# A change to a kernel

A Trainium2 kernel in raw Bass. Each change is traced through the code before it is run; then its result is given, and at the end why.

## The inputs

From the reference program:

~~~python
kernel_name = 'mk_gnn_ffn_d1_gnn_r8_32ab7c'
~~~

The reference program's inputs, by name, type and shape:

~~~text
x: float32 [12500, 256]
src: int32 [212500]
dst: int32 [212500]
L0_gnn_W_layer: float32 [256, 256]
L0_gnn_b_layer: float32 [256]
L0_gnn_w_a1: float32 [1, 256]
L0_gnn_b_a1: float32 [1]
L0_gnn_w_a2: float32 [1, 256]
L0_gnn_b_a2: float32 [1]
L0_ffn_W_gat: float32 [256, 16]
L0_ffn_att_src: float32 [4, 4]
L0_ffn_att_dst: float32 [4, 4]
L0_ffn_b_gat: float32 [16]
L0_ffn_ln_gamma: float32 [16]
L0_ffn_ln_beta: float32 [16]
L0_ffn_W1: float32 [4, 256, 512]
L0_ffn_b1: float32 [4, 512]
L0_ffn_W2: float32 [4, 512, 256]
L0_ffn_b2: float32 [4, 256]
L0_ffn_edge_index: int32 [2, 131072]
~~~

## The kernel

This version passes the check below. Parts that the changes do not touch are left out, as marked.

~~~python
from contextlib import ExitStack, contextmanager
import numpy as np
import concourse.bass as bass
from concourse import mybir
FP32 = mybir.dt.float32
I32 = mybir.dt.int32
BF16 = mybir.dt.bfloat16
ALU = mybir.AluOpType
ACT = mybir.ActivationFunctionType
AX = mybir.AxisListType
P = 128
NODES = 12500
D = 256
TILES = -(-NODES // P)
PADDED = TILES * P
LAST = NODES - (TILES - 1) * P
W = 2048
# ... lines 18 to 20 left out
HE = HEADS * EXPERTS
# ... lines 22 to 25 left out
LOW = (1 << 14) - 1
PAD_ROW = PADDED - 1
GW_IN = 24
# ... lines 29 to 34 left out
        self.cols = 16 * -(-self.tiles // 16)
# ... lines 36 to 38 left out
GNN = Graph(212500)
GATE_EDGES = 131072
GATE_TILES = -(-(GATE_EDGES + NODES) // P)
GC = 66
GATE_CHUNKS = GATE_TILES // GC
assert GATE_CHUNKS * GC == GATE_TILES
BATCH = 6
BATCHES = GC // BATCH
CH = 20
# ... lines 48 to 56 left out
HALF = W // 2
SEVEN = 7
X_RING = 6
MIX_RING = 9
# ... lines 61 to 67 stand in the diff
POINTS = len(SORT_AT)
class Tally:
    def __init__(self, sem, start=0):
        self.sem, self.base, self.local = sem, start, 0
        self.made = 0
    def add(self, ins, k=1):
        ins.then_inc(self.sem, k)
        return self.pass_by(k)
    def pass_by(self, k=1):
        self.local += k
        self.made += k
        return self.n
    @property
    def n(self):
        return self.base + self.local
# ... lines 83 to 108 left out
def sort_asks():
    at, n = [], 59
# ... lines 111 to 134 left out
LATE = -(-MIX_FROM // EXPERTS)
# ... lines 136 to 150 left out
def program(nc, a, out, consts):
    ctx = ExitStack()
    with ctx:
        def sb(name, shape, dt=FP32):
            return ctx.enter_context(nc.sbuf_tensor(name, shape, dt))
        def sem(name):
            return ctx.enter_context(nc.semaphore(name))
        def dram(name, shape, dt=FP32):
            return nc.dram_tensor(name, shape, dt, kind="Internal").ap()
        h_table = dram("h_table", (2 * PADDED, ROW))
        step_blocks = dram("step_blocks", (GNN.q // P, P), I32)
        x1_rows = dram("x1_rows", (TILES // SEVEN, P, SEVEN * D))
        xT_tiles = dram("xT_tiles", (TILES // SEVEN, P, SEVEN * D))
        gate_table = dram("gate_table", (PADDED, GW_IN))
        y_rows = dram("y_rows", (GROUPS, P, EXPERTS * 2 * D))
        MEM = sb("MEM", [P, 30720 + 17552])
        R1, WK = MEM[:, 0:30720], MEM[:, 30720:]
        FK = sb("FK", [P, 1280])
        FI = sb("FI", [P, 1280])
        sort_bufs = [WK[:, 1920 + i * W:1920 + (i + 1) * W] for i in range(2)]
        spare = WK[:, 6016:7040]
        XR = R1[:, 0:TILES * D].rearrange("p (t d) -> p t d", d=D)
        ACC = R1[:, 0:TILES * ROW].rearrange("p (t d) -> p t d", d=ROW)
# ... lines 174 to 180 stand in the diff
        ident, iota_row = sb("ident", [P, P]), sb("iota_row", [P, P])
        signs, part_id = sb("signs", [P, 8]), sb("part_id", [P, 1])
        stat = sb("stat", [P, TILES, 2])
        rstd, shift = sb("rstd", [P, TILES]), sb("shift", [P, TILES])
# ... lines 185 to 192 left out
        block_row = sb("block_row", [1, 2, C], I32)
# ... lines 194 to 196 left out
        ps = ctx.enter_context(nc.psum_tensor("ps", [P, 8 * 512], FP32))
# ... lines 198 to 214 left out
        filled, keys_in = sem("filled"), sem("keys_in")
        dve_done, to_turn, turned = sem("dve_done"), sem("to_turn"), sem("turned")
# ... lines 217 to 219 left out
        xn_ready, xn_turned, xT_ready = sem("xn_ready"), sem("xn_turned"), sem("xT_ready")
        lin_ready, lin_copied = sem("lin_ready"), sem("lin_copied")
        rows_out = [sem(f"rows_out{s}") for s in range(2)]
        idx_ready, gate_idx_ready = sem("idx_ready"), sem("gate_idx_ready")
# ... lines 224 to 229 stand in the diff
        resets_turned, resets_kept = sem("resets_turned"), sem("resets_kept")
        lasts_ready, lasts_turned, chain_ready = sem("lasts_ready"), sem("lasts_turned"), sem("chain_ready")
        chain_turned, falls_ready, weights_turned = sem("chain_turned"), sem("falls_ready"), sem("weights_turned")
        apart, edge_rows, ones_set = sem("apart"), sem("edge_rows"), sem("ones_set")
# ... lines 234 to 269 left out
        NP2 = TILES // 2
# ... lines 271 to 288 left out
        early_idx = WK[:, 5504:5504 + GATE_TILES]
# ... lines 290 to 302 left out
        GACC = R1[0:3 * CH, take(PADDED + P)]
# ... lines 304 to 347 left out
        def _(sp):
# ... lines 349 to 351 left out
            sp.wait_ge(filled, 4)
            def load_keys(rows, cols, parts):
                n = rows.shape[0] // parts
                r, c = (sort_bufs[i].bitcast(I32) for i in range(2))
                sp.dma_start(r[0:parts, 0:n], rows.rearrange("(p c) -> p c", p=parts)).then_inc(keys_in, 16)
                sp.dma_start(c[0:parts, 0:n], cols.rearrange("(p c) -> p c", p=parts)).then_inc(keys_in, 16)
                sp.dma_start(r[0:HEADER_PARTS, n:n + HEADERS], consts["headers"]).then_inc(keys_in, 16)
            load_keys(a["src"], a["dst"], HEADER_PARTS)
            sp.dma_start(w_nat, a["W_layer"].rearrange("(k p) d -> p k d", p=P)).then_inc(w_in, 16)
            for i, name in enumerate(("w_a2", "w_a1")):
                sp.dma_start(wa[:, :, i], a[name][0, :].rearrange("(k p) -> p k", p=P),
                         allow_slow_non_contiguous=True).then_inc(w_in, 16)
            sp.dma_start(bcol[:, :, 0], a["b_layer"].rearrange("(k p) -> p k", p=P),
                         allow_slow_non_contiguous=True).then_inc(w_in, 16)
# ... lines 366 to 373 left out
            def rows(table, width, base, pair):
                for s in range(2):
                    sp.wait_ge(lin_copied, base + pair * 2 + s + 1)
                    sp.dma_start(table[bass.ds((pair * 2 + s) * P, P), :], lin[s][:, 0:width]).then_inc(rows_out[s], 16)
                    if table is h_table:
                        sp.dma_start(table[bass.ds((pair * 2 + s) * P + PADDED, P), :],
# ... lines 380 to 399 stand in the diff
            def load_x(g):
                s = g % X_RING
                if g >= X_RING:
                    sp.wait_ge(x1_out[s], 16 * (g // X_RING))
# ... lines 404 to 431 left out
            sp.dma_start(b1_cols[:, :], a["b1"].rearrange("e f -> (e f)").rearrange("(c p) -> p c", p=P),
                         allow_slow_non_contiguous=True).then_inc(weights_in, 16)
# ... lines 434 to 490 left out
        def _(pool):
            r, c = (sort_bufs[i].bitcast(I32) for i in range(2))
            pool.memset(r, PAD_ROW).then_inc(filled, 1)
            pool.memset(c, 0).then_inc(filled, 1)
            pool.memset(XR[:, TILES - 1, :], 0.0).then_inc(filled, 2)
            pool.wait_ge(w_in, 16 * 7)
            pool.tensor_copy(bcol[:, :, 1:3], bcol[:, :, 0:1].broadcast_to([P, 2, 2])).then_inc(bias_spread, 1)
            for s in range(2):
                pool.wait_ge(rows_out[s], 32 * NP2)
            pool.wait_ge(idx_ready, 1)
            for c in range(CHUNKS):
                if c == 2:
# ... lines 503 to 513 stand in the diff
                                            bass.IndirectOffsetOnAxis(ap=GI.bitcast(I32)[:, q:q + 1], axis=0)
                                            ).then_inc(rows_landed[c % 2], 16)
            pool.wait_ge(xT7_out[0], 16 * 4)
            pool.wait_ge(gate_idx_ready, 1)
            pool.wait_ge(table_out, 16 * SEVENS)
            for c in range(GATE_CHUNKS):
                if c >= GATE_RING:
                    pool.wait_ge(parts_ready, c - GATE_RING + 1)
                for j in range(GC):
                    q = c * GC + j
                    pool.indirect_dma_start(GR[:, c % GATE_RING, j, :], None, gate_table,
                                            bass.IndirectOffsetOnAxis(ap=FI.bitcast(I32)[:, q:q + 1], axis=0)
                                            ).then_inc(gate_landed[c % GATE_RING], 16)
            for i, g in enumerate(finish_order()):
                rows, signal = (x1in[g % MIX_RING], fin_out[g % MIX_RING]) if g < LATE else (x1_late[g - LATE], late_out)
                pool.wait_ge(fin_ready, 2 * (i + 1))
                if g < GROUPS - 1:
                    pool.dma_start(out[2 * g * P:2 * (g + 1) * P, :].rearrange("(t p) d -> p t d", p=P), rows).then_inc(signal, 16)
                else:
                    pool.dma_start(out[(TILES - 2) * P:(TILES - 1) * P, :], rows[:, 0, :]).then_inc(signal, 16)
                    pool.dma_start(out[(TILES - 1) * P:, :], rows[0:LAST, 1, :]).then_inc(signal, 16)
# ... lines 535 to 538 left out
        def _(act):
            for k in range(4):
                act.wait_ge(prep_turned, 4)
                act.copy(proj[:, k % 2, (k // 2) * P:(k // 2 + 1) * P], ps[:, 2048 + k * P:2048 + (k + 1) * P]).then_inc(prep_copied, 1)
            act.wait_ge(prep_turned, 5)
            for kd in range(2):
                act.copy(proj[:, kd, D:D + 2], ps[:, 2560 + 2 * kd:2562 + 2 * kd]).then_inc(prep_copied, 1)
            act.copy(bias_row[:, D:D + 2], ps[0:3, 3072:3074]).then_inc(prep_copied, 1)
# ... lines 547 to 556 left out
            def keep_xT(t, s, first=False):
# ... lines 558 to 560 left out
                act.copy(xT[s], psT[s]).then_inc(xT_ready, 1)
            def keep_lin(t, s, i=None):
# ... lines 563 to 565 left out
                act.copy(lin[s], psL[s]).then_inc(lin_copied, 1)
# ... lines 567 to 569 left out
            with act.Fori(1, NP2 - 1) as i:
                for s in range(2):
                    norm_x(2 * i + 2 + s, s)
                    keep_xT(2 * i + 1 + s, 1 - s)
                    keep_lin(2 * i + s, s, i)
# ... lines 575 to 581 stand in the diff
                c, j = divmod(q, C)
                if j == 0:
                    act.wait_ge(edge_rows, c + 1)
                if q >= HOTS:
                    act.wait_ge(summed, q - HOTS + 1)
                act.activation(hot[:, q % HOTS, :], iota_row[:, :], ACT.Abs,
                               bias=neg_rows[:, c % 2, j:j + 1]).then_inc(apart, 1)
            act.wait_ge(marks_made, 1)
# ... lines 590 to 592 left out
            for c in range(CHUNKS):
                p = c % 2
                act.wait_ge(scores_turned, c + 1)
                act.activation(rings[p][:, :, D], ones_col.broadcast_to([P, C]), ACT.Identity).then_inc(ones_set, 1)
# ... lines 597 to 599 left out
                act.copy(weights[:, p, 0, :], ps_weights[:, 0:C]).then_inc(weights_kept, 1)
# ... lines 601 to 615 left out
            for g in range(SEVENS + 3):
                if g < SEVENS:
                    part = slice(g * SEVEN, (g + 1) * SEVEN)
                    act.wait_ge(moments_ready, g + 1)
                    act.activation(rstd[:, part], stat[:, part, 1], ACT.Sqrt, bias=eps[:, :]).then_inc(deviations, 1)
                if 2 <= g < SEVENS + 2:
                    for b in range(4):
                        part = slice(512 * b, min(512 * b + 512, SEVEN * D))
                        act.wait_ge(norm_turned, 4 * (g - 2) + b + 1)
                        act.copy(turned7[g - 2][:, part], ps[:, part]).then_inc(xT7_ready, 1)
# ... lines 626 to 631 left out
                if g >= 3:
                    act.wait_ge(table_summed, g - 2)
                    act.copy(table7[g - 3], ps7[(g - 3) % 2]).then_inc(table_ready, 1)
# ... lines 635 to 643 left out
            def gate_step(c, k):
                if k == 1:
                    act.wait_ge(edge_scores_turned, c + 1)
                    act.copy(gVM[:, 0, :, 1:P + 1], ps_src).then_inc(sources_kept, 1)
                if k == 4:
# ... lines 649 to 651 left out
                    act.copy(GR[:, c % GATE_RING, :, HE:CH], ps_shares.rearrange("p h t -> p t h")).then_inc(shares_kept, 1)
                if 5 <= k < 5 + BATCHES:
                    plain_hots(c, k - 5)
            def plain_hots(c, b):
                made = c * BATCHES + b
                at = c * GC + b * BATCH
# ... lines 658 to 660 left out
                for j in range(BATCH):
                    act.activation(off_rows[:, j, :], iota_row[:, :], ACT.Abs, scale=-1.0,
                                   bias=rel[:, at + j:at + j + 1]).then_inc(off_made, 1)
# ... lines 664 to 679 left out
        def _(dve):
            done, ask = Tally(dve_done), Tally(to_turn)
            def link(ins, tally=None):
                tally = tally or done
                dve.wait_ge(tally.sem, tally.add(ins))
            back = Tally(turned)
            def answer(n=1):
                dve.wait_ge(turned, back.pass_by(n))
            dve.memset(eps[:, :], EPS).then_inc(dve_done, 1)
            dve.memset(ones_row[:, :], 1.0).then_inc(dve_done, 1)
# ... lines 690 to 705 left out
            def scales(part, signal):
                link(dve.reciprocal(rstd[:, part], rstd[:, part]))
                dve.scalar_tensor_tensor(shift[:, part], stat[:, part, 0], -1.0, rstd[:, part], ALU.mult, ALU.mult).then_inc(signal, 1)
            def node_statistics():
# ... lines 710 to 716 left out
                dve.wait_ge(dve_done, done.n)
                statistics(bn)
                dve.engine_nop().then_inc(stat_ready, 1)
# ... lines 720 to 733 left out
            def sort_units(g, after_seven=None):
# ... lines 735 to 751 left out
                def directed_stage(j, k):
# ... lines 753 to 755 left out
                    for d in range(2):
# ... lines 757 to 759 left out
                        if d:
                            dve.wait_ge(dve_done, done.n)
# ... lines 762 to 776 left out
                for k in range(12, 19):
# ... lines 778 to 791 left out
                    for mm in range(m - 1, -1, -1):
                        yield from stage(mm, None if mm else ask)
                    answer(2)
                    o = sort_bufs[1 - cur[0]]
# ... lines 796 to 798 left out
                    yield
                    link(dve.tensor_tensor(o[:, 1024:2048], ps[:, 0:1024], spare, ALU.max))
                    cur[0] = 1 - cur[0]
                    yield
# ... lines 803 to 836 stand in the diff
                k_int = keys.bitcast(I32)
                e0, e1, e2 = (scratch[:, i * n:(i + 1) * n].bitcast(I32) for i in range(3))
                link(dve.tensor_scalar(e0, k_int, LOW, None, ALU.bitwise_and))
                yield
                link(dve.tensor_scalar(e1, k_int, 14, LOW, ALU.logical_shift_right, ALU.bitwise_and))
                yield
                link(dve.tensor_scalar(e2, e0, 0, None, ALU.is_equal))
                yield
                link(dve.tensor_scalar(e1, e1, 1 + own, None, ALU.add))
                yield
                link(dve.tensor_tensor(e1, e1, e2, ALU.mult))
                yield
# ... lines 849 to 879 stand in the diff
                dve.wait_ge(keys_in, 80)
                link(dve.tensor_scalar(c, c, 1, None, ALU.add))
                yield
                link(dve.tensor_scalar(r, r, 14, TAG, ALU.logical_shift_left, ALU.bitwise_or))
                yield
                link(dve.tensor_tensor(r, r, c, ALU.bitwise_or))
                yield
                def both(width):
                    return sort_bufs[cur[0]][:, 0:width], sort_bufs[1 - cur[0]][:, 0:width]
                def stage(j, width, tally=None):
                    (lo, hi), (olo, ohi) = (halves(v, j) for v in both(width))
                    done.add(dve.tensor_tensor(olo, lo, hi, ALU.min))
                    if width == W:
# ... lines 893 to 896 left out
                def directed_stage(j, k):
# ... lines 898 to 903 left out
                    dve.wait_ge(dve_done, done.n)
                    cur[0] = 1 - cur[0]
                    yield
                def flip(i, tally=None):
                    old, new = both(HALF)
# ... lines 909 to 911 left out
                def cross(m, width, tally):
                    half = width // 2
                    for h in range(2):
                        answer()
                        part = slice(h * half, (h + 1) * half)
# ... lines 917 to 931 left out
                for m in range(7):
# ... lines 933 to 938 left out
                    new = both(HALF)[1]
# ... lines 940 to 947 left out
                old, new = both(W)
# ... lines 949 to 963 left out
                new = both(W)[1].rearrange("p (h b n) -> p h b n", h=2, b=2)
                link(dve.tensor_copy(sv, turned_keys[:, :, 1, :]))
                yield
                done.add(dve.tensor_tensor(new[:, :, 0, :], turned_keys[:, :, 0, :], sv, ALU.min))
                yield
                link(dve.tensor_tensor(new[:, :, 1, :], turned_keys[:, :, 0, :], sv, ALU.max))
                cur[0] = 1 - cur[0]
                yield
                for j in range(8, -1, -1):
                    yield from stage(j, W, None if j else ask)
                answer(2)
                n = (GATE_TILES - HALF + 7) // 8
                done.add(dve.tensor_copy(FK[:, 0:HALF].rearrange("p (q c) -> p c q", c=8),
                                         ps[:, 0:HALF].rearrange("p (c q) -> p c q", c=8)))
                link(dve.tensor_copy(FK[:, HALF:HALF + 8 * n].rearrange("p (q c) -> p c q", c=8),
                                     ps[:, HALF:W].rearrange("p (c q) -> p c q", c=8)[:, :, 0:n]))
                yield
                yield from index_units(FK[:, 0:GATE_TILES], GATE_TILES, 0, early_idx, WK[:, 1920:],
                                       lambda ins: link(ins, Tally(early_idx_ready)))
                yield
                dve.wait_ge(gate_w_in, 48)
                for w in range(2):
                    link(dve.tensor_tensor(att_prod[:, :, :], gate_w[:, :, 0:HE], att[:, w:w + 1, :].broadcast_to([P, 2, HE]), ALU.mult))
                    link(dve.tensor_reduce(gate_w[:, :, HE + 4 * w:HE + 4 * w + 4],
                                           att_prod[:, :, :].rearrange("p k (h e) -> p k h e", e=EXPERTS), AX.X, ALU.add))
                dve.engine_nop().then_inc(gate_w_ready, 1)
                yield
            units = gate_units()
            def marks(c):
                dve.wait_ge(marks_turned, c + 1)
                done.add(dve.tensor_scalar(brought[:, 2:3], ps_marks[:, 0:1], -1.0, None, ALU.add))
                link(dve.tensor_scalar(EB[:, 1:P + 1], ps_marks, 0.5, BIG, ALU.subtract, ALU.mult), taken)
                dve.tensor_tensor_scan(FSB[:, 1:P + 1], EB[:, 1:P + 1], EB[:, 1:P + 1], BIG, ALU.min,
                                       ALU.min).then_inc(firsts_ready, 1)
            def weights_of(c):
# ... lines 999 to 1015 left out
                dve.wait_ge(dve_done, done.n)
# ... lines 1017 to 1029 left out
                dve.tensor_scalar(MF[:, edges], iota_row[0:C, :], brought[:, 2:3], fall, ALU.is_equal,
                                  ALU.mult).then_inc(falls_ready, 1)
            def add_chunk(c):
# ... lines 1033 to 1035 left out
                for first, n in ((0, 15), (15, C - 15)):
                    _, blocks = nc.values_load_multi_w_load_instructions(
                        block_row[0:1, p, first:first + n],
                        engines=[mybir.EngineType.DVE], min_val=0, max_val=TILES - 1,
                        skip_runtime_bounds_check_because="the blocks are masked and clamped to 0..TILES - 1")
                    for j in range(first, first + n):
                        q = c * C + j
                        if j in SORT_AT:
                            next(units, None)
                        dve.wait_ge(summed, q + 1)
                        target = R1[:, bass.ds(blocks[j - first] * ROW, ROW)]
# ... lines 1047 to 1052 stand in the diff
            marks(0)
            for c in range(CHUNKS):
                weights_of(c)
                add_chunk(c)
                if c < CHUNKS - 1:
                    marks(c + 1)
            for _ in units:
                pass
            dve.wait_ge(added, GNN.steps)
            link(dve.tensor_scalar(rden, ACC[:, :, D], 1e-30, None, ALU.max))
            link(dve.reciprocal(rden, rden))
            def residual(g):
# ... lines 1065 to 1072 left out
                dve.wait_ge(dve_done, done.n)
# ... lines 1074 to 1076 left out
                dve.wait_ge(dve_done, done.n)
                statistics(bn1, slice(SEVEN * g, SEVEN * g + SEVEN))
                dve.engine_nop().then_inc(moments_ready, 1)
# ... lines 1080 to 1082 left out
            for g in range(SEVENS):
                residual(g)
                if g == 0:
                    dve.tensor_copy(FI[:, 0:GATE_TILES].bitcast(I32), early_idx.bitcast(I32)).then_inc(gate_idx_ready, 1)
# ... lines 1087 to 1089 left out
            keys, tmp = FK.bitcast(I32)[:, 0:GATE_TILES], WK[:, 14336:14336 + GATE_TILES].bitcast(I32)
# ... lines 1091 to 1106 left out
            dve.engine_nop().then_inc(flags_taken, 1)
            dve.wait_ge(weights_in, 16 * 5)
            def y_copy(n):
# ... lines 1110 to 1112 left out
                dve.tensor_tensor(ystage[:, n % 4],
                                  ps[:, 2048 + n % 2 * 512:2560 + n % 2 * 512].rearrange("p (t d) -> p t d", t=2),
                                  b2_all[:, n % 4:n % 4 + 1, :].broadcast_to([P, 2, D]), ALU.add).then_inc(y_copied, 1)
            def columns(c, first, n):
                _, at = nc.values_load_multi_w_load_instructions(
# ... lines 1118 to 1120 left out
            def gate_step(c, k):
# ... lines 1122 to 1126 left out
                if k == 0:
# ... lines 1128 to 1136 left out
                    dve.wait_ge(dve_done, done.n)
# ... lines 1138 to 1197 left out
                if 6 <= k < 6 + BATCHES:
                    b = k - 6
                    first = c * GC + b * BATCH
                    at = columns(c, b * BATCH, BATCH)
# ... lines 1202 to 1267 left out
            def mix(g):
# ... lines 1269 to 1271 left out
                for e in range(EXPERTS):
                    for z in range(2):
                        if e:
                            dve.wait_ge(dve_done, before[z])
# ... lines 1276 to 1283 left out
            def late_mix(n):
                g, e = divmod(n, EXPERTS)
                rows = x1_late[g - LATE]
# ... lines 1287 to 1289 left out
                for z in range(2):
                    if e:
                        dve.wait_ge(dve_done, last_of[z])
                    at = 2048 + n % 2 * 512 + z * D
# ... lines 1294 to 1299 left out
                dve.wait_ge(dve_done, done.n)
                if e == EXPERTS - 1:
                    dve.wait_ge(fin_ready, fins.n)
                dve.engine_nop().then_inc(y_copied, 1)
# ... lines 1304 to 1320 left out
        def _(pe):
            asked = Tally(to_turn)
            def asked_for():
                pe.wait_ge(to_turn, asked.pass_by())
            pe.wait_ge(consts_in, 64)
            pe.wait_ge(w_in, 16 * 7)
            pe.wait_ge(dve_done, 3)
            for k in range(4):
                kd, kn = k % 2, k // 2
                pe.transpose(ps[:, 2048 + k * P:2048 + (k + 1) * P], w_nat[:, kn, kd * P:(kd + 1) * P],
                             ident[:, :]).then_inc(prep_turned, 1)
# ... lines 1332 to 1336 left out
            for kn in range(2):
                ins = pe.matmul(ps[0:3, 3072:3074], bcol[:, kn, :], wa[:, kn, :], start=kn == 0, stop=kn == 1)
            ins.then_inc(prep_turned, 1)
            pe.wait_ge(proj_ready, 1)
            def turn_x(t, s, first=False):
                pe.wait_ge(xn_ready, t + 1)
                if not first:
                    pe.wait_ge(xT_ready, t - 1)
                for k in range(2):
                    ins = pe.transpose(psT[s][:, k * P:(k + 1) * P], xn[s][:, k * P:(k + 1) * P], ident[:, :])
                ins.then_inc(xn_turned, 1)
            def project_x(t, s, first=False):
                pe.wait_ge(xT_ready, t + 1)
                if not first:
                    pe.wait_ge(lin_copied, t - 1)
                for k in range(2):
                    pe.matmul(psL[s], xT[s][:, k * P:(k + 1) * P], proj[:, k, :], start=k == 0, stop=False)
                pe.matmul(psL[s], ones_bf[:, :], bias_parts, start=False, stop=True).then_inc(lin_ready, 1)
            def project_pairs(first, last):
                for i in range(first, last):
                    for s in range(2):
                        turn_x(2 * i + 1 + s, 1 - s)
                        project_x(2 * i + s, s)
            turn_x(0, 0, True); turn_x(1, 1, True)
            project_x(0, 0, True); turn_x(2, 0); project_x(1, 1, True)
            with pe.Fori(1, PAIRS_FIRST) as i:
                for s in range(2):
                    turn_x(2 * i + 1 + s, 1 - s)
                    project_x(2 * i + s, s)
            def sort_turn(c, n=16):
                asked_for()
                for i in range(n):
                    ins = pe.transpose(ps[:, i * P:(i + 1) * P], sort_bufs[c][:, i * P:(i + 1) * P], ident[:, :])
                    if i in (n // 2 - 1, n - 1):
# ... lines 1371 to 1386 stand in the diff
                if unit in gate_turns:
                    sort_turn(*gate_turns[unit])
# ... lines 1389 to 1394 stand in the diff
            turn_marks(0)
            for c in range(CHUNKS):
                p = c % 2
                pe.wait_ge(firsts_ready, c + 1)
                pe.transpose(ps_resets, FSB[:, P:P + 1].broadcast_to([C, 2]), ident[0:C, 0:C]).then_inc(resets_turned, 1)
                pe.wait_ge(resets_kept, c + 1)
                pe.wait_ge(rows_landed[p], 16 * C * (c // 2 + 1))
                pe.transpose(ps_scores, rings[p][:, :, D], ident[:, :]).then_inc(scores_turned, 1)
                pe.wait_ge(lasts_ready, c + 1)
                pe.transpose(ps_lasts, FT[:, 390:650].rearrange("p (v n) -> p n v", v=2)[:, P, :],
                             ident[0:C, 0:C]).then_inc(lasts_turned, 1)
                pe.wait_ge(chain_ready, c + 1)
                pe.transpose(ps_chain, chain[:, p, 0:C], ident[0:2, 0:2]).then_inc(chain_turned, 1)
                pe.wait_ge(exp_done, c + 1)
                pe.transpose(ps_weights[:, 0:C], EX[:, 1:P + 1], ident[0:C, 0:C]).then_inc(weights_turned, 1)
                pe.wait_ge(weights_kept, 2 * c + 2)
                pe.wait_ge(falls_ready, c + 1)
                pe.transpose(ps_weights[:, C:2 * C], MF[:, 1:P + 1], ident[0:C, 0:C]).then_inc(falls_turned, 1)
                for j in range(C):
# ... lines 1414 to 1417 left out
                    at = 2048 + q % BANKS * 512
# ... lines 1419 to 1426 left out
            pe.wait_ge(added, GNN.steps)
            def turn_seven(g):
                for z in range(SEVEN):
# ... lines 1430 to 1432 left out
                    for k in range(2):
                        part = slice(z * D + k * P, z * D + (k + 1) * P)
                        ins = pe.transpose(ps[:, part], turned7[g][:, part], ident[:, :])
                    if z % 2 or z == SEVEN - 1:
                        ins.then_inc(norm_turned, 1)
            def project_seven(g):
# ... lines 1439 to 1441 left out
                for z in range(SEVEN):
                    for k in range(2):
                        ins = pe.matmul(ps7[g % 2][:, z * GW_IN:(z + 1) * GW_IN],
                                        turned7[g][:, z * D + k * P:z * D + (k + 1) * P], gate_w[:, k, :],
                                        start=k == 0, stop=k == 1)
                ins.then_inc(table_summed, 1)
# ... lines 1448 to 1454 left out
            def hidden(n):
# ... lines 1456 to 1458 left out
                for f in range(4):
                    if n >= 2:
                        pe.wait_ge(gelu_done, (n - 2) * 4 + (f | 1) + 1)
                    for k in range(2):
                        ins = pe.matmul(ps[:, (n % 2) * 1024 + f * 256:(n % 2) * 1024 + (f + 1) * 256],
                                        w1[:, k, e * HID + f * P:e * HID + (f + 1) * P],
                                        xe[:, g % 2, :, k, :], start=k == 0, stop=k == 1)
                    ins.then_inc(hid_ready, 1)
            def outputs(n):
# ... lines 1468 to 1470 left out
                at = 2048 + n % 2 * 512
                for t in range(2):
                    late = n >= LATE * EXPERTS
                    for f in range(4):
                        ins = pe.matmul(ps[:, at + t * 256:at + (t + 1) * 256],
                                        hidT[:, n % 2, f, t * P:(t + 1) * P], w2[:, 4 * (n % 4) + f, :],
                                        start=f == 0, stop=f == 3 and not late)
                    if late:
                        ins = pe.matmul(ps[:, at + t * 256:at + (t + 1) * 256], ones_row[:, :], b2_all[0:1, n % 4, :],
                                        start=False, stop=True)
                ins.then_inc(y_ready, 1)
            def gate_step(c, k):
# ... lines 1483 to 1489 left out
                if k == 1:
# ... lines 1491 to 1494 left out
                    for h in range(HEADS):
                        ins = pe.transpose(ps_dst[:, h, :], chunk[:, :, HE + 4 + h], ident[:, :])
                    ins.then_inc(edge_scores_turned, 1)
                if k == 2:
# ... lines 1499 to 1501 left out
                    pe.transpose(ps_heads, gVM[:, 1, :, 0], ident[0:GC, 0:GC]).then_inc(ends_turned, 1)
# ... lines 1503 to 1506 left out
                if k == 4:
                    pe.wait_ge(shares_done, c + 1)
                    for h in range(HEADS):
                        ins = pe.transpose(ps_shares[:, h, :], gEX[:, h, 1:P + 1], ident[0:GC, 0:GC])
# ... lines 1511 to 1514 left out
                if 6 <= k < 6 + BATCHES:
# ... lines 1516 to 1519 left out
                    for j in range(BATCH):
                        if j % 3 == 0 and b:
                            pe.wait_ge(agg_added, c * GC + (b - 1) * BATCH + j + 3)
                        at = (psA, psB)[j // 3] + j % 3 * P
                        ins = pe.matmul(ps[0:3 * CH, at:at + P], parts[:, b * BATCH + j].rearrange("p k c -> p (k c)"),
# ... lines 1525 to 1527 left out
            def fold_sums(i):
# ... lines 1529 to 1532 left out
                for t in range(25 * i, min(25 * i + 25, TILES)):
                    at = (psA, psB)[i % 2] + (t - 25 * i) * CH
                    ins = pe.matmul(ps[:, at:at + CH], GACC[:, t * P:(t + 1) * P], fold, start=True, stop=True)
# ... lines 1536 to 1548 left out
def shape_constants():
    part = np.arange(P)
# ... lines 1551 to 1553 left out
    return {
        "ident": np.eye(P, dtype=np.float32),
        "iota_row": np.tile(part.astype(np.float32), (P, 1)),
# ... lines 1557 to 1577 left out
~~~

## The check

Each version is built for the chip and then run in the instruction-level simulator with its race detector on. The run must end, and the outputs must be finite and agree with the reference within bounds. A version can fail by a data race, a semaphore race, a deadlock, NaN or inf, wrong values, a read of memory that it has not written, or a refusal by the build. The simulator fills memory that was never written with NaN and refuses most reads of bytes that still belong to an earlier tile.

## Change 1, to the kernel above

~~~diff
--- before.py
+++ after.py
@@ -61,7 +61,10 @@
 C = 29
 CHUNKS = GNN.steps // C
 assert CHUNKS * C == GNN.steps and CHUNKS % 2 == 0
-PAIRS_FIRST, PAIRS_BETWEEN = 14, 4
+PAIRS_FIRST, PAIRS_BETWEEN = 13, 5
+EARLY = 3 * P
+OVERLAP = P
+assert OVERLAP >= TILES and PAIRS_FIRST + 7 * PAIRS_BETWEEN == TILES // 2 - 1
 BANKS = 3
 HOTS, AHEAD = 4, 2
 SORT_AT = (3, 8, 13, 18, 23)
@@ -174,7 +177,11 @@
         FREE = TILES * ROW
         rings = [v.rearrange("p (s w) -> p s w", w=ROW) for v in
                  (WK[:, 7040:7040 + C * ROW], MEM[:, FREE:FREE + C * ROW])]
-        KS = MEM[:, FREE + 3914:FREE + 3914 + GNN.q]
+        KE, early_mask, early_scratch = FK[:, 0:EARLY], FK[:, EARLY:2 * EARLY], FI[:, 0:3 * EARLY]
+        REST = GNN.q - EARLY
+        KR, rest_mask = WK[:, 0:OVERLAP + REST], WK[:, OVERLAP + REST:2 * (OVERLAP + REST)]
+        rest_scratch = WK[:, OVERLAP + REST:OVERLAP + REST + 3 * REST]
+        assert OVERLAP + 4 * REST <= 7040
         GI = WK[:, 14496:14496 + GNN.q]
         RV = WK[:, 16416:16416 + GNN.q // 2].bitcast(BF16)
         step_max = WK[:, 17376:17376 + GNN.q // P]
@@ -224,6 +231,7 @@
         headers_made = sem("headers_made")
         rows_landed = [sem(f"rows_landed{s}") for s in range(2)]
         maxima_ready, blocks_out = sem("maxima_ready"), sem("blocks_out")
+        acc_cleared = sem("acc_cleared")
         marks_made, block_row_in = sem("marks_made"), [sem(f"block_row_in{s}") for s in range(2)]
         marks_turned, marks_taken = sem("marks_turned"), sem("marks_taken")
         firsts_ready, scores_turned = sem("firsts_ready"), sem("scores_turned")
@@ -380,20 +388,23 @@
                                      lin[s][:, 1:1 + width]).then_inc(rows_out[s], 16)
             with sp.Fori(0, NP2) as i:
                 rows(h_table, ROW, 0, i)
-            sp.wait_ge(filled, 8)
-            for i in range(2):
-                sp.dma_start(sort_bufs[i].bitcast(I32)[:, 0:HALF],
-                             a["edge_index"][1 - i, :].rearrange("(p c) -> p c", p=P)).then_inc(keys_in, 16)
             sp.dma_start(gate_w[:, :, 0:HE], a["W_gat"].rearrange("(k p) n -> p k n", p=P)).then_inc(gate_w_in, 16)
             for w, name in enumerate(("att_src", "att_dst")):
                 sp.dma_start(att[:, w, :], a[name].rearrange("h e -> (h e)").partition_broadcast(P)).then_inc(gate_w_in, 16)
-            n = GNN.q // P
-            sp.wait_ge(maxima_ready, 1)
-            sp.dma_start(step_blocks.rearrange("j p -> p j"), step_max.bitcast(I32),
-                         allow_slow_non_contiguous=True).then_inc(blocks_out, 16)
-            sp.wait_ge(blocks_out, 16)
+            def store_blocks(i, first, last):
+                sp.wait_ge(maxima_ready, i + 1)
+                sp.dma_start(step_blocks[first:last, :].rearrange("j p -> p j"), step_max[:, first:last].bitcast(I32),
+                             allow_slow_non_contiguous=True).then_inc(blocks_out, 16)
+                sp.wait_ge(blocks_out, 16 * (i + 1))
             blocks_flat = step_blocks.rearrange("j p -> (j p)").rearrange("(o n) -> o n", o=1)
+            store_blocks(0, 0, EARLY // P)
             for c in range(CHUNKS):
+                if c == 2:
+                    store_blocks(1, EARLY // P, GNN.q // P)
+                    sp.wait_ge(filled, 8)
+                    for i in range(2):
+                        sp.dma_start(sort_bufs[i].bitcast(I32)[:, 0:HALF],
+                                     a["edge_index"][1 - i, :].rearrange("(p c) -> p c", p=P)).then_inc(keys_in, 16)
                 if c >= 2:
                     sp.wait_ge(added, (c - 1) * C)
                 sp.dma_start(block_row[:, c % 2, :], blocks_flat[:, c * C:(c + 1) * C]).then_inc(block_row_in[c % 2], 16)
@@ -503,11 +514,10 @@
                     pool.wait_ge(filled, 8)
                     pool.iota(sort_bufs[gate_turn_buffers()[13][0]].bitcast(I32)[:, HALF:W], pattern=[[-1, HALF]],
                               base=2 * P * HALF - 1 - P * HALF, channel_multiplier=-HALF).then_inc(headers_made, 1)
-                if c == 1:
-                    pool.wait_ge(maxima_ready, 1)
-                    pool.wait_ge(marks_made, 1)
                 for j in range(C):
                     q = c * C + j
+                    if q == EARLY:
+                        pool.wait_ge(idx_ready, 2)
                     if c >= 2:
                         pool.wait_ge(summed, q - 2 * C + 1)
                     pool.indirect_dma_start(rings[c % 2][:, j, :], None, h_table,
@@ -575,7 +585,12 @@
             keep_xT(TILES - 1, 1)
             keep_lin(TILES - 2, 0, NP2 - 1)
             keep_lin(TILES - 1, 1, NP2 - 1)
+            for first in range(0, FREE, W):
+                part = slice(first, min(first + W, FREE))
+                act.copy(R1[:, part], iota_row[:, 0:1].broadcast_to([P, part.stop - first])).then_inc(acc_cleared, 1)
             def rows_of(c):
+                if c == EARLY // C:
+                    act.wait_ge(marks_made, 2)
                 act.activation(neg_rows[:, c % 2, :], RV[:, c * C:(c + 1) * C], ACT.Identity, scale=-1.0,
                                bias=1.0).then_inc(edge_rows, 1)
             def distance(q):
@@ -803,34 +818,24 @@
                     for j in range(9, -1, -1):
                         yield from stage(j, ask if k == 18 and j == 0 else None)
                 answer(2)
-            def spread_units(g, keys):
-                link(dve.memset(keys, 0.0))
-                n = g.cols // 16
-                link(dve.tensor_copy(keys[:, 0:g.cols].rearrange("p (q c) -> p c q", c=16),
-                                     ps[:, 0:2048].rearrange("p (c q) -> p c q", c=16)[:, :, 0:n]))
-                yield
-                bufs = [WK[:, 1920 + i * g.q:1920 + (i + 1) * g.q].bitcast(I32) for i in range(4)]
-                cu, at = keys.bitcast(I32), -1
+            def sorted_columns(keys, first, last):
+                return (keys.rearrange("p (q c) -> p c q", c=16),
+                        ps[:, 0:2048].rearrange("p (c q) -> p c q", c=16)[:, :, first // 16:last // 16])
+            def spread_units(keys, mask):
+                cu, moving = keys.bitcast(I32), mask.bitcast(I32)
                 for bit in range(6, -1, -1):
                     by = 1 << bit
-                    mask, moving = bufs[0], bufs[1]
-                    at = 2 if at != 2 else 3
-                    new = bufs[at]
-                    link(dve.tensor_scalar(mask, cu, 31 - 21 - bit, 31, ALU.logical_shift_left, ALU.arith_shift_right))
-                    link(dve.tensor_tensor(moving, cu, mask, ALU.bitwise_and))
-                    yield
-                    link(dve.tensor_tensor(new, cu, moving, ALU.bitwise_xor))
-                    o = new if bit else keys.bitcast(I32)
-                    if not bit:
-                        link(dve.tensor_copy(o[:, 0:by], new[:, 0:by]))
-                    link(dve.tensor_tensor(o[:, by:], new[:, by:], moving[:, :-by], ALU.bitwise_or))
-                    cu = o
+                    link(dve.tensor_scalar(moving, cu, 31 - 21 - bit, 31, ALU.logical_shift_left, ALU.arith_shift_right))
+                    link(dve.tensor_tensor(moving, cu, moving, ALU.bitwise_and))
+                    link(dve.tensor_tensor(cu, cu, moving, ALU.bitwise_xor))
+                    link(dve.tensor_tensor(cu[:, by:], cu[:, by:], moving[:, :-by], ALU.bitwise_or))
                     yield
             dve.wait_ge(filled, 4)
             dve.wait_ge(keys_in, 48)
             for _ in sort_units(GNN, node_statistics):
                 pass
-            for _ in spread_units(GNN, KS):
+            link(dve.tensor_copy(*sorted_columns(KE, 0, EARLY)))
+            for _ in spread_units(KE, early_mask):
                 pass
             ready = Tally(idx_ready)
             def index_units(keys, n, own, dest, scratch, last):
@@ -849,31 +854,42 @@
                 link(dve.tensor_tensor(e0, e0, e1, ALU.add))
                 yield
                 last(dve.tensor_scalar(dest.bitcast(I32), e0, -1, 0, ALU.add, ALU.max))
-            for _ in index_units(KS, GNN.q, PADDED, GI, WK[:, 1920:], lambda ins: link(ins, ready)):
+            def row_marks(keys, dest, scratch):
+                k_int, n = keys.bitcast(I32), dest.shape[1]
+                e0, e1 = (scratch[:, i * n:(i + 1) * n].bitcast(I32) for i in range(2))
+                link(dve.tensor_scalar(e0, k_int, LOW, None, ALU.bitwise_and))
+                link(dve.tensor_scalar(e0, e0, 1, None, ALU.min))
+                link(dve.tensor_scalar(e1, k_int, 14, 127, ALU.logical_shift_right, ALU.bitwise_and))
+                link(dve.scalar_tensor_tensor(dest, e1, 1, e0, ALU.add, ALU.mult), rows_marked)
+            def step_maxima(part):
+                answer()
+                top, n = step_max[:, part], part.stop - part.start
+                link(dve.tensor_reduce(top, ps[:, 0:n * P].rearrange("p (j n) -> p j n", n=P), AX.X, ALU.max))
+                link(dve.tensor_scalar(top.bitcast(I32), top.bitcast(I32), 21, 127,
+                                       ALU.logical_shift_right, ALU.bitwise_and))
+                link(dve.tensor_scalar(top.bitcast(I32), top.bitcast(I32), TILES - 1, None, ALU.min), maxima)
+            def ask_for_steps():
+                dve.engine_nop().then_inc(to_turn, 1)
+                ask.pass_by()
+            rows_marked, maxima = Tally(marks_made), Tally(maxima_ready)
+            for _ in index_units(KE, EARLY, PADDED, GI[:, 0:EARLY], early_scratch, lambda ins: link(ins, ready)):
                 pass
-            dve.engine_nop().then_inc(to_turn, 1)
-            ask.pass_by()
-            k_int = KS.bitcast(I32)
-            e0, e1 = (WK[:, 1920 + i * GNN.q:1920 + (i + 1) * GNN.q].bitcast(I32) for i in range(2))
-            link(dve.tensor_scalar(e0, k_int, LOW, None, ALU.bitwise_and))
-            link(dve.tensor_scalar(e0, e0, 1, None, ALU.min))
-            link(dve.tensor_scalar(e1, k_int, 14, 127, ALU.logical_shift_right, ALU.bitwise_and))
-            dve.scalar_tensor_tensor(RV, e1, 1, e0, ALU.add, ALU.mult).then_inc(marks_made, 1)
-            dve.wait_ge(marks_made, 1)
-            n = GNN.q // P
-            answer()
-            link(dve.tensor_reduce(step_max, ps[:, 0:GNN.q].rearrange("p (j n) -> p j n", n=P), AX.X, ALU.max))
-            link(dve.tensor_scalar(step_max.bitcast(I32), step_max.bitcast(I32), 21, 127,
-                                   ALU.logical_shift_right, ALU.bitwise_and))
-            dve.tensor_scalar(step_max.bitcast(I32), step_max.bitcast(I32), TILES - 1, None,
-                              ALU.min).then_inc(maxima_ready, 1)
-            dve.engine_nop().then_inc(filled, 4)
-            dve.wait_ge(lin_copied, TILES)
-            done.add(dve.memset(R1[:, 0:FREE], 0.0))
+            done.add(dve.memset(KR[:, GNN.cols - EARLY + OVERLAP:], 0.0))
+            link(dve.tensor_copy(*sorted_columns(KR[:, 0:GNN.cols - EARLY + OVERLAP], EARLY - OVERLAP, GNN.cols)))
+            ask_for_steps()
+            row_marks(KE, RV[:, 0:EARLY], early_scratch)
+            step_maxima(slice(0, EARLY // P))
             for v, value in ((T1[:, 0:1], -BIG), (MF[:, 0:1], -BIG), (FSB[:, 0:1], BIG), (EB[:, 129:130], BIG),
                              (chain[:, 1, C:C + 1], -BIG)):
                 done.add(dve.memset(v, value))
-            dve.wait_ge(dve_done, done.n)
+            for _ in spread_units(KR, rest_mask):
+                pass
+            for _ in index_units(KR[:, OVERLAP:], REST, PADDED, GI[:, EARLY:], rest_scratch, lambda ins: link(ins, ready)):
+                pass
+            ask_for_steps()
+            row_marks(KR[:, OVERLAP:], RV[:, EARLY:], rest_scratch)
+            step_maxima(slice(EARLY // P, GNN.q // P))
+            dve.engine_nop().then_inc(filled, 4)
             def gate_units():
                 cur = [0]
                 r, c = (sort_bufs[i].bitcast(I32)[:, 0:HALF] for i in range(2))
@@ -1047,6 +1063,8 @@
                         at = 2048 + q % BANKS * 512
                         if q:
                             dve.wait_ge(added, q)
+                        else:
+                            dve.wait_ge(acc_cleared, -(-FREE // W))
                         dve.scalar_tensor_tensor(target, target, falls[:, p, j:j + 1], ps[:, at:at + ROW],
                                                  ALU.mult, ALU.add).then_inc(added, 1)
             taken, lasts = Tally(marks_taken), Tally(lasts_ready)
@@ -1371,16 +1389,17 @@
                         ins.then_inc(turned, 1)
             for n, c in enumerate(turn_buffers()):
                 sort_turn(c)
-                if n % 2 and n // 2 < 7:
+                if n % 2:
                     project_pairs(PAIRS_FIRST + n // 2 * PAIRS_BETWEEN, PAIRS_FIRST + (n // 2 + 1) * PAIRS_BETWEEN)
-            project_pairs(PAIRS_FIRST + 7 * PAIRS_BETWEEN, NP2 - 1)
-            turn_x(TILES - 1, 1)
-            project_x(TILES - 2, 0)
-            project_x(TILES - 1, 1)
-            asked_for()
-            for j in range(GNN.q // P):
-                ins = pe.transpose(ps[:, j * P:(j + 1) * P], KS[:, j * P:(j + 1) * P], ident[:, :])
-            ins.then_inc(turned, 1)
+                if n == 13:
+                    turn_x(TILES - 1, 1)
+                    project_x(TILES - 2, 0)
+                    project_x(TILES - 1, 1)
+            for keys, n in ((KE, EARLY // P), (KR[:, OVERLAP:], REST // P)):
+                asked_for()
+                for j in range(n):
+                    ins = pe.transpose(ps[:, j * P:(j + 1) * P], keys[:, j * P:(j + 1) * P], ident[:, :])
+                ins.then_inc(turned, 1)
             gate_turns = dict(zip(sort_asks(), gate_turn_buffers()))
             def turn_at(c, point):
                 unit = c * POINTS + point
@@ -1389,6 +1408,8 @@
             def turn_marks(c):
                 if c:
                     pe.wait_ge(marks_taken, c)
+                if c == EARLY // C:
+                    pe.wait_ge(marks_made, 2)
                 pe.transpose(ps_marks, RV[:, c * C:(c + 1) * C], ident_bf[:, :]).then_inc(marks_turned, 1)
             pe.wait_ge(lin_copied, TILES)
             pe.wait_ge(marks_made, 1)
~~~

### Trace

**Step 1. Hunks in order.**
- Constants: `PAIRS_FIRST, PAIRS_BETWEEN = 13, 5`; new `EARLY` = 384, `OVERLAP` = 128, and an assert.
- Buffers: `KS` goes. `KE` and `early_mask` live in `FK`, `early_scratch` in `FI`; `KR`, `rest_mask` and `rest_scratch` live in `WK` from column 0.
- Semaphores: new `acc_cleared`.
- SP: the block store is split in two, and the edge loads into `sort_bufs` move to `c == 2`.
- Pool: the waits on `maxima_ready` and `marks_made` at `c == 1` go; `idx_ready` 2 is awaited at `q == EARLY`.
- ACT: clears `R1[:, 0:FREE]`; waits `marks_made` 2 in `rows_of(13)`.
- DVE: the spread works in place; indices, marks and maxima come in two rounds; the first add waits on `acc_cleared`.
- PE: projection trips are redistributed; two rounds of step transposes; a wait in `turn_marks(13)`.

**Step 2. Sizes.** `TILES` = ceil(12500/128) = 98. `GI` starts at 14496, `RV` at 16416 and `step_max` at 17376, and `RV` takes q/2 columns, so the layout fits `GNN.q` = 1920. That gives `REST` = 1536 and `KR` = `WK[:, 0:1664]`. `rest_scratch` ends at 128+4·1536 = 6272, within the asserted 7040. `ROW` is in an omitted line, but `rings[p][:, :, D]` needs at least 257. Ring 0 starts at 7040, and 29·257 = 7453 ends it at 14493, just under `GI`; 258 would end at 14522 and overlap `GI`. So `ROW` = 257 and `FREE` = 25186.

**Step 3. Does the split spread lose keys?** A shift is seven bits, at most 127. Sorted columns 256 and up go to `KR[0:]`, so a key from column 255 reaches at most 382, inside `KE`. A key from column 256 to 383 that crosses 384 is dropped by `cu[:, by:]` in `KE` but is present in `KR`, where it lands past `OVERLAP`. With cols = 16·104 = 1664, the copy covers (104−16)·16 = 1408 columns of `KR`, and the memset starts at 1664−384+128 = 1408. Values are preserved. The in-place operations read and write the same columns, and the shifted operand is in a separate buffer; each is followed by a `link` wait.

**Step 4. Do the turn counts on PE and DVE agree?** The `sort_units` loop is `range(12, 19)`, seven rounds with two answers or asks each, with a final ask at `k == 18 and j == 0`; some of its lines are left out. The old guard `n // 2 < 7` fits 14 or 15 turns, n up to 14, where 14 is even and projects nothing. 13 + 7·5 = 48 = `NP2 - 1`, as asserted. Each `ask_for_steps` is matched by one `asked_for` and each `ins.then_inc(turned, 1)` by one `answer()`. The first ask follows both copies out of `ps[:, 0:2048]`, so PE does not overwrite sorted keys before they are taken. No deadlock here.

**Step 5. Does SP stall the chain?** `store_blocks(0, 0, 3)` gives steps 0..383, enough for chunks 0 and 1 (0..57). At `c == 2` it waits on `maxima_ready` 2 and `filled` 8, both from DVE before its chunk loop and before any `added`. DVE's later wait for `keys_in` 80 is met by those loads, which need no add. This closes.

**Step 6. The clear on ACT.** `range(0, 25186, 2048)` makes 13 trips and `-(-FREE // W)` is 13. The source, `iota_row[:, 0:1]`, is zero. The copies follow ACT's last `keep_lin`; DVE awaits all 13 before the first target. SBUF to SBUF is legal for ACT. The reads of `XR` by DVE statistics precede ACT's normalisation through `stat_ready`, though the matching waits are in omitted lines.

**Step 7. What did the removed Pool wait protect?** Ring 1 is `MEM[:, FREE:FREE + C * ROW]` = `MEM[:, 25186:32639]`. `WK` is `MEM[:, 30720:]`, so ring 1 covers `WK` columns 0..1918. The old `KS` was at 29100..31019, also in ring 1, and the old Pool waited at `c == 1` until maxima and marks had been taken. The new `KR`, `WK[:, 0:1664]`, is `MEM[:, 30720:32384]`, again in ring 1. Slot j starts at 25186+257j: slot 21 is 30583..30839 and enters `KR`; slots 22 to 27 lie within 30840..32381, wholly in `KR`; slot 28 starts at 32382.

**Step 8. Is there another order between them?** Pool waits `idx_ready` 1, which DVE gives at the end of `index_units(KE, ...)`. Pool then issues q = 0..28 into ring 0 and q = 29..57 into ring 1. The printed block holds waits only at `c == 2`, at `q == EARLY` (384, chunk 13), and on `summed` for `c >= 2`. So q = 50 (j = 21) to 57 write `WK` with only `idx_ready` 1 behind them.

DVE, after that same increment, does `memset(KR[:, 1408:])`, the copy into `KR[:, 0:1408]`, 28 spread instructions on `KR`, the indices and the marks; PE transposes `KR[:, OVERLAP:]` as well. None of these awaits `rows_landed`, and the gathers await none of them. Each `idx_ready` 2, `marks_made` 2 and `maxima_ready` 2 comes after the `KR` work, and Pool passes none before q = 57.

The Trainium skill's DMA page says ordering for dependent accesses comes from a completion semaphore; here no such wait links the two sides. The gathers and the `KR` instructions touch the same bytes, unordered.

**Step 9. Remaining places.** `rows_of(13)` and `turn_marks(13)` cover columns 377..405 and both wait for marks 2. Gathers from 384 wait for `idx_ready` 2. `filled` 8 is given after the second `step_maxima`, so refilling `sort_bufs` follows the use of `rest_scratch`. `FK` at 768 columns and `FI` at 1152 fit 1280.

**Step 10. Weighing.** The split arithmetic, handshakes and clear hold. The one fault is ring 1 over `KR`: a missing order on every schedule, whether or not the times coincide. Corrupted keys could also give wrong rows or step numbers, but only through this overlap. The forecast is that the race detector reports Pool's chunk 1 gathers against DVE or PE accesses to `KR`.

Verdict before the run: it fails with a data race (chance of passing: 4 in 100).

### Result

The version failed with a data race.

~~~text
RaceCondition: Single-core race (core 0)
WRITE(MEM) without proper synchronization with prior op WRITE(MEM) which is DVE instruction #663, but this WRITE is only synchronized with DVE instructions through #661. The current op is SDMA packets on SWDGE queue 0 (qPoolDynamic) engines 0,1,2,3,4,5,6,7,8,9,10,11,12,13,14,15 (#50 on engine 0).
Prior Instruction I-26379 : DVE TensorCopy out=[dt.float32@MEM_set+30720:[[48272, 128], [1, 16], [16, 94]]] in=[dt.float32@ps_set+16:[[4096, 128], [128, 16], [1, 94]]]  update:S[dve_done]++1
Current Instruction I-1404 :  PL DMACopy out=[dt.float32@MEM_set+30583:[[48272, 128], [1, 257]]] in=[dt.float32@h_table_set:[[257, 25088], [1, 257]], dt.int32@MEM_set+45266:[[48272, 128], [1, 1]], R[Pool_last_index_1402]] queue=qPoolDynamic mode=Copy oob_is_err=True cce_op=AluOpType.bypass single_packet=False ant_dge_precooked=False  update:S[rows_landed1]+=16
~~~

## Trying a fix

Step 8 found it: the gather at `MEM+30583` is ring 1's slot 21, its index at 45266 is `GI[:, 50]`, and DVE #663 copies 94·16 columns into `KR`. Slot 28 also reaches `rest_scratch`. Pool needs `maxima_ready` 2 before q = 50; earlier gathers stay free.

~~~diff
--- before.py
+++ after.py
@@ -517,4 +517,6 @@
                 for j in range(C):
                     q = c * C + j
+                    if q == C + (30720 - FREE) // ROW:
+                        pool.wait_ge(maxima_ready, 2)
                     if q == EARLY:
                         pool.wait_ge(idx_ready, 2)
~~~

The second `maxima_ready` increment follows every linked DVE use of `KR`, `rest_mask` and `rest_scratch`, and PE's transposes through `answer()`. The slot number is (30720-25186)//257 = 21, so q = 50. Neither DVE nor PE needs a chunk 1 gather to reach that increment, so no cycle forms. What remains is a second fault in left-out aliases, likely where DVE's dropped `lin_copied` wait mattered; a pass is more probable. Chance of passing: 80 in 100.

The patched version passed the check.

The pass confirms that the order Pool lacked was the fault; no second fault in left-out aliases showed. The patched version was not run on a chip. It cures: `maxima_ready` 2 covers DVE's accesses and PE's reads. It gives up the overlap of gathers 50 to 57 with the late preparation. The later `idx_ready` 2 wait was redundant before the patch too: Pool awaits `filled` 8 at `c == 2`, and DVE gives that after `idx_ready` 2. Moving `KR` past the ring also needs less scratch, since 1920 + 128 + 4·1536 = 8192 exceeds 7040.

## Why change 1 failed

The Trainium skill's page "Trainium Architecture — The Big Picture" calls unsynchronised concurrent access to the same memory a real hazard; that rule decides the case.

Before the change, Pool's waits at `c == 1` on `maxima_ready` and `marks_made` held all of ring 1 back until the old `KS` had been used. The change removed both while its late buffers still lay under that ring.

A chip would be exposed too: gathered rows and keys can overwrite each other. That was not run.

The trace in hindsight. The forecast was right. Steps 7 and 8 decided it, with slot 21 and `idx_ready` 1 as the wait in front of it; the message bears out the missing order, and the `ROW` = 257 inferred in step 2.

Step 3 is wrong in its count: "With cols = 16·104 = 1664, the copy covers (104−16)·16 = 1408 columns". The message's `[16, 94]` gives 1504, so cols is 1760 and the memset also starts at 1504. Step 8 repeats it in "`memset(KR[:, 1408:])`" and "`KR[:, 0:1408]`"; both should be 1504. The finding does not depend on it.

Step 8 is also wrong that each second signal "comes after the `KR` work": `idx_ready` 2 is given before the marks read `KR` and before PE transposes it, and `marks_made` 2 does not wait for those transposes. Of the three, only `maxima_ready` 2 follows both, and it is the one the patched version awaits. Step 10's "The one fault is ring 1 over `KR`" is incomplete: slot 28 reaches `WK` column 1918 and so enters `rest_mask` and `rest_scratch`, which start at 1664; the same wait covers these.

Steps 4 and 6 rested partly on left-out lines (the sort's asks, the `stat_ready` wait); the patched version keeps that code and passes.

To carry over. When an edit splits preparation into an early and a late part and lets a consumer start after the early one, compare the late part's buffers, in absolute columns, with everything the consumer reads or writes before a wait that covers the late part's use of them. For each removed wait, check which buffer reuse it also ordered.
